# A change to a kernel

A Trainium2 kernel in raw Bass. Each change is traced through the code before it is run; then its result is given, and at the end why.

## The inputs

From the reference program:

~~~python
kernel_name = 'mk_gnn_resnorm_d4_gnn_r8_0e3061'
~~~

The reference program's inputs, by name, type and shape:

~~~text
x: float32 [12500, 128]
src: int32 [200000]
dst: int32 [200000]
edge_attr_128: float32 [200000, 128]
edge_weight: float32 [200000]
L0_gnn_W: float32 [128, 256]
L0_gnn_b: float32 [128]
L1_gnn_W1: float32 [128, 128]
L1_gnn_att_l1: float32 [4, 32]
L1_gnn_att_r1: float32 [4, 32]
L1_gnn_b1: float32 [128]
L1_gnn_W2: float32 [128, 128]
L1_gnn_att_l2: float32 [4, 32]
L1_gnn_att_r2: float32 [4, 32]
L1_gnn_b2: float32 [128]
L2_gnn_ln_gamma: float32 [128]
L2_gnn_ln_beta: float32 [128]
L2_gnn_W1: float32 [128, 256]
L2_gnn_b1: float32 [256]
L2_gnn_W2: float32 [256, 128]
L2_gnn_b2: float32 [128]
L2_gnn_Wt: float32 [128, 128]
L2_gnn_bt: float32 [128]
L3_gnn_W: float32 [128, 128]
L3_gnn_b: float32 [128]
L3_gnn_Wres: float32 [128, 128]
L3_gnn_bres: float32 [128]
~~~

## The kernel

This version passes the check below. Parts that the changes do not touch are left out, as marked.

~~~python
from contextlib import ExitStack
import numpy as np
import concourse.bass as bass
from concourse import mybir
ALU = mybir.AluOpType
ACT = mybir.ActivationFunctionType
AX = mybir.AxisListType
F32 = mybir.dt.float32
BF16 = mybir.dt.bfloat16
I32 = mybir.dt.int32
U32 = mybir.dt.uint32
P = 128
# ... lines 13 to 33 left out
U = 4
ITERS = C // (4 * U)
# ... lines 36 to 38 left out
def wait_again(eng, sem, value):
    if not (isinstance(value, int) and value <= 0):
        eng.wait_ge(sem, value)
class Sems:
    def __init__(self, nc, ctx, phase):
        self.nc, self.ctx, self.phase, self.all = nc, ctx, phase, []
# ... lines 45 to 57 left out
        self.before = [[0] * U for _ in range(4)]
    def wait(self, eng, i, g, chunks=range(U)):
# ... lines 60 to 78 left out
def repeat(ap, n):
    return ap.unsqueeze(1).broadcast_to([ap.shape[0], n, ap.shape[1]])
def build_constants(nc, T):
    with ExitStack() as ctx:
        S = Sems(nc, ctx, "const")
        filled, cut, copied = S("filled"), S("cut"), S("copied")
        with nc.Block() as block:
# ... lines 86 to 104 left out
            def _(dve):
                dve.wait_ge(cut, 6)
                nc.vector.tensor_copy(T.iota_b[:, :], T.iota_i[:, :]).then_inc(copied, 1)
                nc.vector.tensor_scalar(T.iota1_f[:, :], T.iota_i[:, :], 1.0, None, ALU.add).then_inc(copied, 1)
                nc.vector.tensor_copy(T.part_f[:, :], T.part_i[:, :]).then_inc(copied, 1)
                nc.vector.tensor_copy(T.ident_b[:, :], T.ident[:, :]).then_inc(copied, 1)
# ... lines 111 to 114 left out
def build_prepare(nc, T, X):
    with ExitStack() as ctx:
        S = Sems(nc, ctx, "prep")
# ... lines 118 to 126 left out
        ps = [ctx.enter_context(nc.psum_tensor(f"ps_prep{k}", [P, 512], F32)) for k in range(2)]
# ... lines 128 to 210 left out
def build_histogram(nc, T, X):
    with ExitStack() as ctx:
        S = Sems(nc, ctx, "hist")
# ... lines 214 to 223 left out
        ps = [ctx.enter_context(nc.psum_tensor(f"ps_hist{k}", [P, 512], F32)) for k in range(2)]
# ... lines 225 to 234 left out
        with nc.Block() as block:
            @block.vector
            def _(dve):
                def unit(k, i, g, m, n):
                    dve.wait_ge(counted, n + 1)
                    for hot, width, iota, key in ((hot_lo[k], P, wide1, key_lo[k]), (hot_hi[k], NT, wide, key_hi[k])):
                        here = key[:, bass.ds(i, 1), 4 * g:4 * g + m].broadcast_to([P, width, m])
                        ins = nc.vector.tensor_tensor(hot[:, :, 0:m], iota[:, 0:width, 0:m], here, ALU.is_equal)
# ... lines 243 to 245 left out
                nc.vector.tensor_copy(wide1[:, :, :], spread(T.iota1_f[:, :], U)).then_inc(written, 1)
# ... lines 247 to 264 left out
            def _(pe):
                pe.sem_inc(counted, 2)
                for k in range(2):
                    nc.tensor.matmul(ps[k][:, 0:NT], T.ident_b[:, :], T.zero_b[:, 0:NT], start=True, stop=False,
# ... lines 269 to 277 left out
def build_offsets(nc, T):
    with ExitStack() as ctx:
        S = Sems(nc, ctx, "offs")
# ... lines 281 to 288 left out
        pc = ctx.enter_context(nc.psum_tensor("ps_cnt", [P, 512], F32))
        pp = ctx.enter_context(nc.psum_tensor("ps_pre", [P, 512], F32))
        pf = ctx.enter_context(nc.psum_tensor("ps_fst", [P, 512], F32))
        NW = -(-C // 512)
        pt = [ctx.enter_context(nc.psum_tensor(f"ps_til{k}", [P, 512], F32)) for k in range(NW)]
# ... lines 294 to 332 left out
def build_place(nc, T, X, by_src):
# ... lines 334 to 340 left out
    with ExitStack() as ctx:
        S = Sems(nc, ctx, name)
# ... lines 343 to 347 left out
        def sb(n, shape, dt):
            return ctx.enter_context(nc.sbuf_tensor(f"{name}_{n}", shape, dt))
        def pb(n):
            return ctx.enter_context(nc.psum_tensor(f"{name}_{n}", [P, 512], F32))
# ... lines 352 to 373 left out
        with nc.Block() as block:
# ... lines 375 to 419 left out
            def _(act):
                def unit(i, g, m):
                    T.moves.wait_last(act, i, g)
                    nc.scalar.copy(rec[g][:, 0:m, width - 4:width],
                                   meta[:, 4 * g:4 * g + m, bass.ds(i, 1), :].squeeze(2)).then_inc(meta_ready, 1)
                    for j in range(m):
# ... lines 426 to 428 left out
                        nc.scalar.copy(table[j % 2][:, :], ps_table[j % 2][:, 0:NT]).then_inc(table_read, 1)
                turns(act, unit)
            @block.vector
            def _(dve):
                dve.sem_inc(rows_free, 2)
                dve.sem_inc(at_read, 2)
                def front(i, g, m):
# ... lines 436 to 440 left out
                    nc.vector.tensor_tensor(lo_hot[k][:, 0:m, :], repeat(T.iota1_f[:, :], m), spread(lo, P), ALU.is_equal)
                    nc.vector.tensor_tensor(hi_hot[k][:, 0:m, :], repeat(T.iota_b[:, 0:NT], m), spread(hi, NT), ALU.is_equal)
# ... lines 443 to 477 left out
            def _(pe):
# ... lines 479 to 486 left out
                def rows(i, g, m):
                    k = g % 2
                    pe.wait_ge(rows_free, i * 4 + (g + 1))
                    pick = T.ident_b[0:R, bass.ds(i, 1)].broadcast_to([R, P])
# ... lines 491 to 536 left out
def near(i, g, k, depth=4, count=ITERS):
    j, h = i + (g + k) // depth, (g + k) % depth
    return None if isinstance(j, int) and not 0 <= j < count else (j, h)
# ... lines 540 to 543 left out
def build_flags(nc, T, X, by_src):
    name = "fls" if by_src else "fld"
    m, keys, reset = (T.m_src, X.keys_src, X.reset_src) if by_src else (T.m_dst, X.keys_dst, X.reset_dst)
    with ExitStack() as ctx:
        S = Sems(nc, ctx, name)
# ... lines 549 to 556 left out
        ps = [ctx.enter_context(nc.psum_tensor(f"{name}_ps{k}", [P, 512], F32)) for k in range(4)]
# ... lines 558 to 611 left out
def build_max_edges(nc, T, X):
    with ExitStack() as ctx:
        S = Sems(nc, ctx, "mx")
# ... lines 615 to 618 left out
        def sb(n, shape, dt=F32):
            return ctx.enter_context(nc.sbuf_tensor("mx_" + n, shape, dt))
        def pb(n):
            return ctx.enter_context(nc.psum_tensor("mx_" + n, [P, 512], F32))
# ... lines 623 to 627 left out
        hot = [sb(f"hot{k}", [P, U, P]) for k in range(2)]
        ps_x, ps_b, ps_n = ([pb(f"ps_{n}{k}") for k in range(2)] for n in "xbn")
        with nc.Block() as block:
# ... lines 631 to 649 left out
            def _(dve):
# ... lines 651 to 664 left out
                def unit(i, g):
                    if then := near(i, g, 3):
                        take_index(*then)
# ... lines 668 to 676 left out
                    nc.vector.tensor_tensor(hot[g % 2][:, :, :], repeat(T.iota1_f[:, :], U),
                                            spread(T.last_src[:, bass.ds(i * 4 * U + g * U, U)], P),
                                            ALU.is_equal).then_inc(hot_ready, 1)
                    if past := near(i, g, -2):
# ... lines 681 to 685 left out
            def _(act):
                act.dma_start(T.m_dst[:, :, :], X.rec_dst.rearrange("(c p) f -> p c f", p=P)).then_inc(m_in, 16)
                def unit(i, g):
# ... lines 689 to 691 left out
                    nc.scalar.copy(vals[g % 2][:, :], ps_b[g % 2][:, :]).then_inc(vals_ready, 1)
# ... lines 693 to 695 left out
            def _(pe):
# ... lines 697 to 709 left out
                def pick(i, g):
# ... lines 711 to 713 left out
                    for j in range(U):
                        ins = nc.tensor.matmul(ps_n[g % 2][:, j * D:(j + 1) * D], hot[g % 2][:, j, :],
# ... lines 716 to 718 left out
                def unit(i, g):
                    if then := near(i, g, 1):
                        turn(*then)
                    turn_back(i, g)
                    if past := near(i, g, -1):
# ... lines 724 to 728 left out
def build_gat_logits(nc, T, X, name):
    with ExitStack() as ctx:
        S = Sems(nc, ctx, name)
        idx_ready, hot_ready, hot_turned, hot_copied, ar_read, z_ready, pool_step = (S(n) for n in (
            "idx_ready", "hot_ready", "hot_turned", "hot_copied", "ar_read", "z_ready", "pool_step"))
        stored = [S(f"stored{k}") for k in range(4)]
        def sb(n, shape, dt=F32):
            return ctx.enter_context(nc.sbuf_tensor(f"{name}_{n}", shape, dt))
        def pb(n):
            return ctx.enter_context(nc.psum_tensor(f"{name}_{n}", [P, 512], F32))
        idx = [sb(f"idx{k}", [P, U], U32) for k in range(4)]
        rows = [sb(f"rows{k}", [P, U, HEADS, HID + 1]) for k in range(4)]
        hot = [sb(f"hot{k}", [P, U, P]) for k in range(2)]
        hot_t = [sb(f"hot_t{k}", [P, U * P]) for k in range(2)]
        ps_t = [pb(f"ps_t{k}") for k in range(2)]
        ps_a = [pb(f"ps_a{k}") for k in range(2)]
        with nc.Block() as block:
# ... lines 746 to 767 left out
            def _(dve):
# ... lines 769 to 771 left out
                def make_hot(i, g):
                    wait_again(dve, hot_turned, i * 4 + (g - 1))
                    nc.vector.tensor_tensor(hot[g % 2][:, :, :], repeat(T.iota1_f[:, :], U),
                                            spread(T.m_dst[:, bass.ds(i * 4 * U + g * U, U), 2], P),
                                            ALU.is_equal).then_inc(hot_ready, 1)
                for g in range(3):
                    take_index(0, g)
                make_hot(0, 0)
                def unit(i, g):
                    if then := near(i, g, 3):
                        take_index(*then)
                    if then := near(i, g, 1):
                        make_hot(*then)
# ... lines 785 to 791 left out
            def _(act):
                def unit(i, g):
                    act.wait_ge(hot_turned, i * 4 + (g + 1))
                    wait_again(act, ar_read, i * 4 + (g - 1))
                    nc.scalar.copy(hot_t[g % 2][:, :], ps_t[g % 2][:, :]).then_inc(hot_copied, 1)
                turns(act, unit)
            @block.tensor
            def _(pe):
                def turn_hot(i, g):
                    pe.wait_ge(hot_ready, i * 4 + (g + 1))
                    wait_again(pe, hot_copied, i * 4 + (g - 1))
                    for j in range(U):
                        ins = nc.tensor.transpose(ps_t[g % 2][:, j * P:(j + 1) * P], hot[g % 2][:, j, :], T.ident[:, :])
                    ins.then_inc(hot_turned, 1)
                turn_hot(0, 0)
                def unit(i, g):
                    k = g % 2
                    if then := near(i, g, 1):
                        turn_hot(*then)
                    tiles = tiles_of(nc, mybir.EngineType.PE, T.tile_d, i, g)
                    pe.wait_ge(hot_copied, i * 4 + (g + 1))
                    wait_again(pe, z_ready, i * 4 + (g - 1))
                    for j in range(U):
                        ins = nc.tensor.matmul(ps_a[k][:, j * HEADS:(j + 1) * HEADS], hot_t[k][:, j * P:(j + 1) * P],
# ... lines 816 to 820 left out
def build_gat_softmax(nc, T, X, name):
    with ExitStack() as ctx:
        S = Sems(nc, ctx, name)
# ... lines 824 to 826 left out
        def sb(n, shape, dt=F32):
            return ctx.enter_context(nc.sbuf_tensor(f"{name}_{n}", shape, dt))
# ... lines 829 to 835 left out
        ps = [ctx.enter_context(nc.psum_tensor(f"{name}_ps{k}", [P, 512], F32)) for k in range(4)]
        ps_r = ctx.enter_context(nc.psum_tensor(f"{name}_ps_r", [P, 512], F32))
        ps_c = ctx.enter_context(nc.psum_tensor(f"{name}_ps_c", [P, 512], F32))
# ... lines 839 to 931 left out
def build_gat_sums(nc, T, X, name):
    with ExitStack() as ctx:
        S = Sems(nc, ctx, name)
# ... lines 935 to 937 left out
        def sb(n, shape, dt=F32):
            return ctx.enter_context(nc.sbuf_tensor(f"{name}_{n}", shape, dt))
        rows = [sb(f"rows{k}", [P, U * HEADS, HID + 1]) for k in range(4)]
        hot = [sb(f"hot{k}", [P, U, P]) for k in range(4)]
        hx = [sb(f"hx{k}", [P, U * HEADS, HID + 1]) for k in range(4)]
        ps = [[ctx.enter_context(nc.psum_tensor(f"{name}_ps{k}{h}", [P, 512], F32)) for h in range(2)] for k in range(4)]
        def exps(i, g):
            return T.z[:, bass.ds(i * 4 * U + g * U, U), :]
        with nc.Block() as block:
# ... lines 947 to 953 left out
            @block.vector
            def _(dve):
                nc.vector.memset(T.acc[:, :], 0.0).then_inc(cleared, 1)
                found = []
                def tiles(i, g):
                    if g % 2 == 0:
                        found[:] = tiles_of(nc, mybir.EngineType.DVE, T.tile_d, i, g, 2)
                    dve.wait_ge(summed, i * 4 + (g + 1))
                    return found[g % 2 * U:(g % 2 + 1) * U]
                def add(i, g, j, tiles):
                    wait_again(dve, added, i * 16 + (U * g + j))
                    acc = T.acc[:, bass.ds(tiles[j] * ROW, ROW)]
                    nc.vector.tensor_tensor(acc, acc, ps[g][j // 2][:, (j % 2) * ROW:(j % 2 + 1) * ROW], ALU.add)\
                        .then_inc(added, 1)
                def make_hot(i, g, j):
                    key = T.m_dst[:, bass.ds(i * 4 * U + (g * U + j), 2), 2]
                    return nc.vector.tensor_tensor(hot[g][:, j:j + 2, :], repeat(T.iota1_f[:, :], 2), spread(key, P),
                                                   ALU.is_equal)
                dve.wait_ge(cleared, 1)
                def unit(i, g):
                    past = near(i, g, -2)
                    if past:
                        at = tiles(*past)
                        add(*past, 0, at)
                    make_hot(i, g, 0)
                    if past:
                        add(*past, 1, at)
                    make_hot(i, g, 2).then_inc(hot_ready, 1)
                    if past:
                        add(*past, 2, at)
                        add(*past, 3, at)
                turns(dve, unit)
                for g in (2, 3):
                    at = tiles(ITERS - 1, g)
                    for j in range(U):
                        add(ITERS - 1, g, j, at)
            @block.gpsimd
            def _(pool):
                def unit(i, g):
                    wait_again(pool, summed, i * 4 + (g - 3))
                    pool.wait_ge(rows_in[g], i * 16 + 16)
                    nc.gpsimd.tensor_tensor(hx[g][:, :, 0:HID], rows[g][:, :, 0:HID],
                                            spread(exps(i, g).rearrange("p u h -> p (u h)"), HID), ALU.mult)\
                        .then_inc(hx_ready, 1)
                turns(pool, unit)
            @block.scalar
            def _(act):
                def unit(i, g):
                    wait_again(act, summed, i * 4 + (g - 3))
                    nc.scalar.copy(hx[g][:, :, HID], exps(i, g).rearrange("p u h -> p (u h)")).then_inc(ex_ready, 1)
                turns(act, unit)
            @block.tensor
            def _(pe):
                def unit(i, g):
                    n, k = i * 4 + g, g
                    pe.wait_ge(hot_ready, n + 1)
                    pe.wait_ge(ex_ready, n + 1)
                    pe.wait_ge(hx_ready, n + 1)
                    wait_again(pe, added, i * 16 + (4 * (g - 3)))
                    for j in range(U):
                        ins = nc.tensor.matmul(ps[k][j // 2][:, (j % 2) * ROW:(j % 2 + 1) * ROW], hot[k][:, j, :],
                                               hx[k][:, j * HEADS:(j + 1) * HEADS, :].rearrange("p h c -> p (h c)"),
                                               start=True, stop=True)
                    ins.then_inc(summed, 1)
                turns(pe, unit)
        S.clear()
def build_mlp_edges(nc, T, X):
    with ExitStack() as ctx:
        S = Sems(nc, ctx, "ml")
        (idx_ready, hot_ready, hot_turned, hot_copied, own_read, part_ready, in_ready, turned, act_in, hid_ready,
         act_hid, theta_ready, msg_ready, summed, added, pool_step, cleared, widened) = (S(n) for n in (
             "idx_ready", "hot_ready", "hot_turned", "hot_copied", "own_read", "part_ready", "in_ready", "turned",
             "act_in", "hid_ready", "act_hid", "theta_ready", "msg_ready", "summed", "added", "pool_step", "cleared",
             "widened"))
        attr_in = [S(f"attr_in{k}") for k in range(4)]
        def sb(n, shape, dt=F32):
            return ctx.enter_context(nc.sbuf_tensor("ml_" + n, shape, dt))
        def pb(n):
            return ctx.enter_context(nc.psum_tensor("ml_" + n, [P, 512], F32))
        idx = [sb(f"idx{k}", [P, U], U32) for k in range(4)]
# ... lines 1034 to 1045 stand in the diff
        PE_T, DVE_T = mybir.EngineType.PE, mybir.EngineType.DVE
        with nc.Block() as block:
            @block.gpsimd
            def _(pool):
                def unit(i, g):
                    pool.wait_ge(idx_ready, i * 4 + (g + 1))
                    wait_again(pool, msg_ready, i * 4 + (g - 3))
                    pool.sem_inc(pool_step, 1)
                    for j in range(U):
                        pool.indirect_dma_start(rows[g][:, j, :], None, X.h2row[:, :],
                                                bass.IndirectOffsetOnAxis(ap=idx[g][:, j:j + 1], axis=0))\
                            .then_inc(T.moves.sems[g][j], 16)
                turns(pool, unit)
            @block.sync
            def _(sp):
                def unit(i, g):
                    wait_again(sp, turned, i * 4 + (g - 3))
                    a = X.rec_src[bass.ds(i * 4 * U * P + g * U * P, U * P), :]
                    sp.dma_start(attr[g][:, :, :], a.rearrange("(j e) f -> e j f", e=P)[:, :, 0:D]).then_inc(attr_in[g], 16)
                turns(sp, unit)
            @block.vector
            def _(dve):
                nc.vector.memset(T.acc[:, :], 0.0).then_inc(cleared, 1)
                def take_index(i, g):
# ... lines 1070 to 1078 stand in the diff
                    T.moves.wait(dve, i, g)
                    dve.wait_ge(attr_in[g], i * 16 + 16)
                    nc.vector.tensor_tensor(attr[g][:, :, :], attr[g][:, :, :], rows[g][:, :, :], ALU.add)\
                        .then_inc(part_ready, 1)
                    dve.wait_ge(own_read, i * 4 + (g + 1))
                    dve.wait_ge(part_ready, i * 4 + (g + 1))
                    nc.vector.tensor_tensor(attr[g][:, :, :], attr[g][:, :, :],
                                            ps_o[:, :].rearrange("p (j f) -> p j f", f=D), ALU.add).then_inc(in_ready, 1)
                def message(i, g):
                    dve.wait_ge(theta_ready, i * 4 + (g + 1))
                    wait_again(dve, summed, i * 4 + g)
                    nc.vector.tensor_tensor(msg[:, :, :], rows[g][:, :, :],
                                            ps_f[:, :].rearrange("p (j f) -> p j f", f=D), ALU.mult).then_inc(msg_ready, 1)
                def add(i, g):
                    tiles = tiles_of(nc, DVE_T, T.tile_s, i, g)
                    dve.wait_ge(summed, i * 4 + (g + 1))
                    for j in range(U):
                        wait_again(dve, added, i * 16 + (U * g + j))
                        to = T.acc[:, bass.ds(tiles[j] * ROW, D)]
                        nc.vector.tensor_tensor(to, to, ps_s[:, j * D:(j + 1) * D], ALU.add).then_inc(added, 1)
# ... lines 1099 to 1116 stand in the diff
            @block.scalar
            def _(act):
# ... lines 1119 to 1137 stand in the diff
                        wait_again(act, theta_ready, n)
                        nc.scalar.activation(hid[h][:, :], ps_h[h][:, :], ACT.Silu, bias=T.b1c[:, h:h + 1])\
                            .then_inc(act_hid, 1)
                    if then := near(i, g, 1):
                        widen(*then)
                turns(act, unit)
            @block.tensor
# ... lines 1145 to 1153 stand in the diff
                    pe.wait_ge(hot_copied, i * 4 + (g + 1))
                    wait_again(pe, in_ready, i * 4 + g)
                    for j in range(U):
                        ins = nc.tensor.matmul(ps_o[:, j * D:(j + 1) * D], hot_t[g % 2][:, j * P:(j + 1) * P],
                                               T.nodes[:, bass.ds(tiles[j] * D, D)], start=True, stop=True)
                    ins.then_inc(own_read, 1)
                def turn_input(i, g):
                    pe.wait_ge(in_ready, i * 4 + (g + 1))
                    wait_again(pe, act_in, i * 4 + g)
                    for j in range(U):
                        ins = nc.tensor.transpose(ps_x[:, j * P:(j + 1) * P], attr[g][:, j, :], T.ident[:, :])
                    ins.then_inc(turned, 1)
                def hidden(i, g):
                    pe.wait_ge(act_in, i * 4 + (g + 1))
                    for h in range(2):
                        wait_again(pe, act_hid, 2 * (i * 4 + g) + (h - 1))
                        nc.tensor.matmul(ps_h[h][:, :], T.w1[:, h * P:(h + 1) * P], sin[:, :], start=True, stop=True)\
                            .then_inc(hid_ready, 1)
                def theta(i, g):
                    pe.wait_ge(act_hid, 2 * (i * 4 + g) + 2)
                    wait_again(pe, msg_ready, i * 4 + g)
                    nc.tensor.matmul(ps_f[:, :], T.ones_b[0:3, :], T.b2_parts[0:3, :], start=True, stop=False,
                                     skip_group_check=True)
                    for j in range(U):
                        part = ps_f[:, j * D:(j + 1) * D]
                        for h in range(2):
                            ins = nc.tensor.matmul(part, hid[h][:, j * P:(j + 1) * P], T.w2[:, h, :], start=False, stop=(h == 1),
                                                   skip_group_check=True)
                    ins.then_inc(theta_ready, 1)
                def sum_up(i, g):
                    pe.wait_ge(msg_ready, i * 4 + (g + 1))
                    pe.wait_ge(widened, i * 4 + (g + 1))
                    wait_again(pe, added, i * 16 + U * g)
                    for j in range(U):
# ... lines 1188 to 1204 stand in the diff
        T.moves.close(lambda g, j: ITERS)
        S.clear()
def build_gcn_edges(nc, T, X):
    with ExitStack() as ctx:
        S = Sems(nc, ctx, "gc")
        idx_ready, hot_ready, summed, added, pool_step, cleared = (
            S("idx_ready"), S("hot_ready"), S("summed"), S("added"), S("pool_step"), S("cleared"))
        idx = [ctx.enter_context(nc.sbuf_tensor(f"gc_idx{k}", [P, U], U32)) for k in range(4)]
        rows = [ctx.enter_context(nc.sbuf_tensor(f"gc_rows{k}", [P, U, D], F32)) for k in range(4)]
        hot = [ctx.enter_context(nc.sbuf_tensor(f"gc_hot{k}", [P, U, P], F32)) for k in range(2)]
        ps = [ctx.enter_context(nc.psum_tensor(f"gc_ps{k}", [P, 512], F32)) for k in range(2)]
        with nc.Block() as block:
            @block.gpsimd
            def _(pool):
                def unit(i, g):
                    pool.wait_ge(idx_ready, i * 4 + (g + 1))
                    wait_again(pool, summed, i * 4 + (g - 3))
                    pool.sem_inc(pool_step, 1)
                    for j in range(U):
                        pool.indirect_dma_start(rows[g][:, j, :], None, X.h3row[:, :],
                                                bass.IndirectOffsetOnAxis(ap=idx[g][:, j:j + 1], axis=0))\
                            .then_inc(T.moves.sems[g][j], 16)
                turns(pool, unit)
            @block.vector
            def _(dve):
                nc.vector.memset(T.acc[:, :], 0.0).then_inc(cleared, 1)
                def take_index(i, g):
                    T.moves.wait_last(dve, i, g)
                    nc.vector.tensor_copy(idx[g][:, :], T.m_src[:, bass.ds(i * 4 * U + g * U, U), 0]).then_inc(idx_ready, 1)
                def add(i, g):
                    tiles = tiles_of(nc, mybir.EngineType.DVE, T.tile_s, i, g)
                    dve.wait_ge(summed, i * 4 + (g + 1))
                    for j in range(U):
                        wait_again(dve, added, i * 16 + (U * g + j))
                        to = T.acc[:, bass.ds(tiles[j] * ROW, D)]
                        nc.vector.tensor_tensor(to, to, ps[g % 2][:, j * D:(j + 1) * D], ALU.add).then_inc(added, 1)
                for g in range(3):
                    take_index(0, g)
                dve.wait_ge(cleared, 1)
                def unit(i, g):
                    if then := near(i, g, 3):
                        take_index(*then)
                    wait_again(dve, summed, i * 4 + (g - 1))
                    for j in range(U):
                        c = i * 4 * U + (g * U + j)
                        ins = nc.vector.tensor_scalar(hot[g % 2][:, j, :], T.iota1_f[:, :], T.m_src[:, bass.ds(c, 1), 2],
                                                      T.m_src[:, bass.ds(c, 1), 1], ALU.is_equal, ALU.mult)
                    ins.then_inc(hot_ready, 1)
                    if past := near(i, g, -1):
                        add(*past)
                turns(dve, unit)
                add(ITERS - 1, 3)
            @block.tensor
            def _(pe):
                def unit(i, g):
                    pe.wait_ge(hot_ready, i * 4 + (g + 1))
                    wait_again(pe, added, i * 16 + U * (g - 1))
                    for j in range(U):
                        T.moves.wait(pe, i, g, [j])
                        ins = nc.tensor.matmul(ps[g % 2][:, j * D:(j + 1) * D], hot[g % 2][:, j, :], rows[g][:, j, :],
                                               start=True, stop=True)
                    ins.then_inc(summed, 1)
                turns(pe, unit)
        T.moves.close(lambda g, j: ITERS)
        S.clear()
W = 14
NTURN = NT // W
assert NT % W == 0 and W % 2 == 0
WROW = HEADS * (HID + 1)
WCAT = WROW + HEADS
def build_weights(nc, T, X):
    with ExitStack() as ctx:
        S = Sems(nc, ctx, "wt")
        loaded, turned, dve_at = S("loaded"), S("turned"), S("dve_at")
        w0 = ctx.enter_context(nc.sbuf_tensor("wt_w0", [P, 2 * D], F32))
        w = [ctx.enter_context(nc.sbuf_tensor(f"wt_gat{k}", [P, D], F32)) for k in range(2)]
        att = [ctx.enter_context(nc.sbuf_tensor(f"wt_att{k}", [P, D], F32)) for k in range(4)]
        prod = ctx.enter_context(nc.sbuf_tensor("wt_prod", [P, D], F32))
        dots = ctx.enter_context(nc.sbuf_tensor("wt_dots", [P, HEADS], F32))
        b2w = ctx.enter_context(nc.sbuf_tensor("wt_b2w", [3, 3, D], F32))
        b2p = ctx.enter_context(nc.sbuf_tensor("wt_b2p", [3, D], BF16))
        ps = ctx.enter_context(nc.psum_tensor("wt_ps", [P, 512], F32))
# ... lines 1287 to 1297 left out
        with nc.Block() as block:
# ... lines 1299 to 1304 left out
            def _(dve):
# ... lines 1306 to 1327 left out
                link(nc.vector.tensor_copy(T.b2_parts[:, :].rearrange("k (j f) -> k j f", f=D), repeat(b2w[:, 2, :], U)))
# ... lines 1329 to 1337 left out
def build_nodes(nc, T, X, kind):
# ... lines 1339 to 1343 left out
    with ExitStack() as ctx:
        S = Sems(nc, ctx, "n" + kind)
# ... lines 1346 to 1349 left out
        def sb(n, shape, dt=F32):
            return ctx.enter_context(nc.sbuf_tensor(f"n{kind}_{n}", shape, dt))
# ... lines 1352 to 1358 left out
        pa = [ctx.enter_context(nc.psum_tensor(f"n{kind}_pa{k}", [P, 512], F32)) for k in range(2)]
        py = [ctx.enter_context(nc.psum_tensor(f"n{kind}_py{k}", [P, 512], F32)) for k in range(2)]
        def loop(eng, step):
            turns(eng, step, depth=W, count=NTURN)
        with nc.Block() as block:
# ... lines 1364 to 1378 left out
            def _(dve):
# ... lines 1380 to 1436 left out
                def step(i, k):
                    if then := near(i, k, 2, W, NTURN):
                        before(*then)
# ... lines 1440 to 1442 left out
            def _(act):
                if weight is None:
                    return
                def step(i, k):
# ... lines 1447 to 1454 left out
                    nc.scalar.copy(vt[k % 2][:, 0:w], pa[k % 2][:, 0:w]).then_inc(copied, 1)
                loop(act, step)
            @block.tensor
            def _(pe):
# ... lines 1459 to 1469 left out
                def step(i, k):
                    n = i * W + k
                    if then := near(i, k, 1, W, NTURN):
                        turn(*then)
# ... lines 1474 to 1486 left out
def build_norm(nc, T, X, kind):
# ... lines 1488 to 1491 left out
    with ExitStack() as ctx:
        S = Sems(nc, ctx, "m" + kind)
# ... lines 1494 to 1497 left out
        def sb(n, shape, dt=F32):
            return ctx.enter_context(nc.sbuf_tensor(f"m{kind}_{n}", shape, dt))
# ... lines 1500 to 1508 left out
        pa = [ctx.enter_context(nc.psum_tensor(f"m{kind}_pa{k}", [P, 512], F32)) for k in range(2)]
        py = [ctx.enter_context(nc.psum_tensor(f"m{kind}_py{k}", [P, 512], F32)) for k in range(2)]
# ... lines 1511 to 1513 left out
        with nc.Block() as block:
# ... lines 1515 to 1526 left out
            def _(act):
# ... lines 1528 to 1531 left out
                def step(i, k):
# ... lines 1533 to 1535 left out
                    nc.scalar.copy(vt[k % 2][:, :], pa[k % 2][:, 0:P]).then_inc(copied, 1)
                    if past := near(i, k, -3, W, NTURN):
# ... lines 1538 to 1547 left out
            def _(dve):
# ... lines 1549 to 1594 left out
                def step(i, k):
                    norm(i, k)
                    if weight is not None:
                        if past := near(i, k, -2, W, NTURN):
# ... lines 1599 to 1604 left out
            def _(pe):
# ... lines 1606 to 1613 left out
                def step(i, k):
                    n = i * W + k
                    if then := near(i, k, 1, W, NTURN):
                        turn(*then)
# ... lines 1618 to 1628 left out
def build(nc, X):
    with ExitStack() as ctx:
        T = Bag()
        T.moves = Moves(nc, ctx)
        def sb(c, name, shape, dt):
            t = c.enter_context(nc.sbuf_tensor(name, shape, dt))
            return t
        T.ident = sb(ctx, "ident", [P, P], F32)
        T.ident_b = sb(ctx, "ident_b", [P, P], BF16)
        T.ones = sb(ctx, "ones", [P, P], F32)
        T.ones_b = sb(ctx, "ones_b", [P, P], BF16)
        T.iota1_f = sb(ctx, "iota1_f", [P, P], F32)
        T.tile_s = sb(ctx, "tile_s", [1, C], I32)
        T.tile_d = sb(ctx, "tile_d", [1, C], I32)
        T.m_src = sb(ctx, "m_src", [P, C, 4], F32)
        with ExitStack() as sort:
            T.before = sb(sort, "before", [P, P], F32)
# ... lines 1646 to 1677 left out
        T.acc = sb(ctx, "acc", [P, max(NT * ROW, 2 * SLEN)], F32)
        T.cat1 = sb(ctx, "cat1", [P, WCAT], F32)
        T.cat2 = sb(ctx, "cat2", [P, WCAT], F32)
        T.w0t = sb(ctx, "w0t", [P, 2 * D], F32)
        T.w1 = sb(ctx, "w1", [P, 2 * D], F32)
        T.w2 = sb(ctx, "w2", [P, 2, D], F32)
        T.wt = sb(ctx, "wt", [P, D], F32)
        T.w3 = sb(ctx, "w3", [P, D], F32)
        T.wres = sb(ctx, "wres", [P, D], F32)
        T.b1c = sb(ctx, "b1c", [P, 2], F32)
        T.b0r = sb(ctx, "b0r", [1, D], F32)
        T.b2_parts = sb(ctx, "b2_parts", [3, U * D], BF16)
        T.btr = sb(ctx, "btr", [1, D], F32)
        T.b3r = sb(ctx, "b3r", [1, D], F32)
        T.bresr = sb(ctx, "bresr", [1, D], F32)
        T.bg1 = sb(ctx, "bg1", [P, D], F32)
        T.bg2 = sb(ctx, "bg2", [P, D], F32)
        T.gamma = sb(ctx, "gamma", [P, D], F32)
        T.beta = sb(ctx, "beta", [P, D], F32)
        T.stats = sb(ctx, "stats", [P, NT * 6], F32)
# ... lines 1698 to 1721 left out
        T.nodes = sb(ctx, "nodes_b", [P, NT * D], F32)
# ... lines 1723 to 1760 left out
~~~

## The check

Each version is built for the chip and then run in the instruction-level simulator with its race detector on. The run must end, and the outputs must be finite and agree with the reference within bounds. A version can fail by a data race, a semaphore race, a deadlock, NaN or inf, wrong values, a read of memory that it has not written, or a refusal by the build. The simulator fills memory that was never written with NaN and refuses most reads of bytes that still belong to an earlier tile.

## Change 1, to the kernel above

~~~diff
--- before.py
+++ after.py
@@ -1034,12 +1034,12 @@
         rows = [sb(f"rows{k}", [P, U, D]) for k in range(4)]
         attr = [sb(f"attr{k}", [P, U, D]) for k in range(4)]
         hot = [sb(f"hot{k}", [P, U, P]) for k in range(4)]
-        hot_b = [sb(f"hot_b{k}", [P, U, P], BF16) for k in range(2)]
+        hot_b = [sb(f"hot_b{k}", [P, U, P], BF16) for k in range(4)]
         hot_t = [sb(f"hot_t{k}", [P, U * P]) for k in range(2)]
         sin = sb("sin", [P, U * P])
         hid = [sb(f"hid{k}", [P, U * P]) for k in range(2)]
         msg = sb("msg", [P, U, D])
-        ps_t = ctx.enter_context(nc.psum_tensor("ml_ps_t", [P, 2, U * P], BF16))
+        ps_t = ctx.enter_context(nc.psum_tensor("ml_ps_t", [P, 2 * U * P], BF16))
         ps_o, ps_f, ps_s = pb("ps_o"), pb("ps_f"), pb("ps_s")
         ps_x = pb("ps_x")
         ps_h = [pb(f"ps_h{k}") for k in range(2)]
@@ -1070,9 +1070,9 @@
                     T.moves.wait_last(dve, i, g)
                     nc.vector.tensor_copy(idx[g][:, :], T.m_src[:, bass.ds(i * 4 * U + g * U, U), 0]).then_inc(idx_ready, 1)
                 def make_hot(i, g):
-                    wait_again(dve, hot_turned, i * 4 + (g - 1))
-                    wait_again(dve, widened, i * 4 + (g - 1))
-                    nc.vector.tensor_tensor(hot_b[g % 2][:, :, :], repeat(T.iota1_f[:, :], U),
+                    wait_again(dve, hot_turned, i * 4 + (g - 3))
+                    wait_again(dve, widened, i * 4 + (g - 3))
+                    nc.vector.tensor_tensor(hot_b[g][:, :, :], repeat(T.iota1_f[:, :], U),
                                             spread(T.m_src[:, bass.ds(i * 4 * U + g * U, U), 2], P),
                                             ALU.is_equal).then_inc(hot_ready, 1)
                 def sum_input(i, g):
@@ -1099,18 +1099,18 @@
                 for g in range(3):
                     take_index(0, g)
                 dve.wait_ge(cleared, 1)
-                make_hot(0, 0)
-                make_hot(0, 1)
+                for g in range(3):
+                    make_hot(0, g)
                 sum_input(0, 0)
                 def unit(i, g):
                     if then := near(i, g, 3):
                         take_index(*then)
+                    if then := near(i, g, 1):
+                        sum_input(*then)
+                    if then := near(i, g, 3):
+                        make_hot(*then)
                     if past := near(i, g, -1):
                         add(*past)
-                    if then := near(i, g, 1):
-                        sum_input(*then)
-                    if then := near(i, g, 2):
-                        make_hot(*then)
                     message(i, g)
                 turns(dve, unit)
                 add(ITERS - 1, 3)
@@ -1119,19 +1119,20 @@
                 def copy_hot(i, g):
                     act.wait_ge(hot_turned, i * 4 + (g + 1))
                     wait_again(act, own_read, i * 4 + (g - 1))
-                    nc.scalar.copy(hot_t[g % 2][:, :], ps_t[:, g % 2, :]).then_inc(hot_copied, 1)
+                    nc.scalar.copy(hot_t[g % 2][:, :], ps_t[:, 0:U * P]).then_inc(hot_copied, 1)
                 def widen(i, g):
                     act.wait_ge(hot_ready, i * 4 + (g + 1))
                     wait_again(act, summed, i * 4 + (g - 3))
-                    nc.scalar.copy(hot[g][:, :, :], hot_b[g % 2][:, :, :]).then_inc(widened, 1)
+                    nc.scalar.copy(hot[g][:, :, :], hot_b[g][:, :, :]).then_inc(widened, 1)
                 copy_hot(0, 0)
+                copy_hot(0, 1)
                 widen(0, 0)
                 def unit(i, g):
                     n = i * 4 + g
                     act.wait_ge(turned, n + 1)
                     wait_again(act, hid_ready, 2 * n)
                     nc.scalar.activation(sin[:, :], ps_x[:, :], ACT.Silu).then_inc(act_in, 1)
-                    if then := near(i, g, 1):
+                    if then := near(i, g, 2):
                         copy_hot(*then)
                     for h in range(2):
                         act.wait_ge(hid_ready, 2 * n + (h + 1))
@@ -1145,9 +1146,9 @@
             def _(pe):
                 def turn_hot(i, g):
                     pe.wait_ge(hot_ready, i * 4 + (g + 1))
-                    wait_again(pe, hot_copied, i * 4 + (g - 1))
-                    for j in range(U):
-                        ins = nc.tensor.transpose(ps_t[:, g % 2, j * P:(j + 1) * P], hot_b[g % 2][:, j, :], T.ident_b[:, :])
+                    wait_again(pe, hot_copied, i * 4 + g)
+                    for j in range(U):
+                        ins = nc.tensor.transpose(ps_t[:, j * P:(j + 1) * P], hot_b[g][:, j, :], T.ident_b[:, :])
                     ins.then_inc(hot_turned, 1)
                 def read_own(i, g):
                     tiles = tiles_of(nc, PE_T, T.tile_s, i, g)
@@ -1188,17 +1189,17 @@
                         ins = nc.tensor.matmul(ps_s[:, j * D:(j + 1) * D], hot[g][:, j, :], msg[:, j, :], start=True, stop=True)
                     ins.then_inc(summed, 1)
                 turn_hot(0, 0)
+                turn_hot(0, 1)
                 read_own(0, 0)
                 def unit(i, g):
                     turn_input(i, g)
-                    then = near(i, g, 1)
-                    if then:
+                    if then := near(i, g, 1):
+                        read_own(*then)
+                    if then := near(i, g, 2):
                         turn_hot(*then)
+                    hidden(i, g)
                     if past := near(i, g, -1):
                         sum_up(*past)
-                    hidden(i, g)
-                    if then:
-                        read_own(*then)
                     theta(i, g)
                 turns(pe, unit)
                 sum_up(ITERS - 1, 3)
~~~

### Trace

1. The diff, hunk by hunk, with n = 4i+g.
 - Buffers: `hot_b` goes from 2 to 4 slots; `ps_t` goes from `[P, 2, U*P]` to `[P, 2 * U * P]` bf16.
 - `make_hot`: waits on `hot_turned` and `widened` move from g-1 to g-3, slot `hot_b[g]`.
 - DVE order: prologue makes hots 0, 1, 2; a unit is now take_index(n+3), sum_input(n+1), make_hot(n+3), add(n-1), message(n).
 - ACT: `copy_hot` reads `ps_t[:, 0:U * P]`; `widen` reads `hot_b[g]`; prologue adds copy_hot 1; a unit copies n+2.
 - `turn_hot`: waits `hot_copied` at n, writes `ps_t[:, j * P:(j + 1) * P]`, reads `hot_b[g]`.
 - PE order: prologue adds turn_hot 1; a unit is turn_input(n), read_own(n+1), turn_hot(n+2), hidden(n), sum_up(n-1), theta(n).

2. Sizes. U is 4 and P is 128, so `ps_t` has 1024 bf16 elements, 2048 bytes, one PSUM bank as before. The PSUM tensors are ps_t, ps_o, ps_f, ps_s, ps_x and two ps_h: seven of eight banks. The half in use is elements 0 to 511. Each transpose output is 128 contiguous bf16 elements at byte 0, 256, 512 or 768. The Trainium skill's PSUM page says a 2-byte transpose writes pairs as 4-byte words and is right for unit step, even length and a 4-byte start. All three hold. ACT's read is `[128, 512]` bf16 into a `[128, 512]` fp32 `hot_t`, so shapes match. `hot_b` grows by two slots of 4·128·2 = 1024 bytes, 2 KiB per partition. That growth is small, and C, NT and the left-out allocations prevent a total.

3. Can PE overwrite `ps_t` while ACT still reads it, now that one half serves all? turn_hot(n) waits `hot_copied, i * 4 + g`, that is n, met only when copies 0 to n-1 are complete. For n=1 the wait is 1, for n=6 it is 6. copy_hot(n) waits `hot_turned` n+1, incremented by the last transpose; the TensorE page of the Trainium skill states that matmuls complete in program order. Both directions are held, and PE and ACT never touch this bank together.

4. Is a `hot_b` slot rewritten too early? make_hot(m) writes slot m%4, whose previous user was m-4. That user's transpose brings `hot_turned` to m-3 and its widening brings `widened` to m-3. The waits are exactly those: m=4 waits for 1 and 1, m=9 for 6 and 6. For m=0..3 the constants are at most 0 and the slots are fresh. Each slot is written by DVE before its readers: turn_hot(n) and widen(n) both wait `hot_ready` n+1. The old DVE write m-4 is finished too, since its reader waited for it.

5. Does the early copy damage `hot_t`? copy_hot(n+2) writes `hot_t[n%2]`. Its wait, with own index m=n+2, is `own_read` at m-1 = n+1, so read_own(n) has finished. read_own(n+1) reads the other slot after `hot_copied` n+2. For copy_hot(0,1) the wait is 0 and slot 1 is unused. This closes.

6. Every item must be produced once. make_hot: 0, 1, 2 then n+3. turn_hot and copy_hot: 0, 1 then n+2. widen, sum_input and read_own: 0 then n+1. In the last iteration, `near(i, g, 2)` at g=2 gives j=ITERS and returns None for an integer i; at g=1 it gives (ITERS-1, 3). At a register i it always returns a pair, so the final trip must be peeled. `turns` is left out, but the old DVE unit already used distances 3 and 2 through it, so new distance 2 on ACT and PE asks for no other span than the passing distance 1 did: both can reach only i+1.

7. Prologue by hand. DVE issues hots 0 to 2, then its first add in sum_input(0) once the rows and attr have landed, then waits `own_read` 1. PE transposes hot 0 (hot_turned 1), then needs `hot_copied` 1. ACT copy_hot 0 gives it. PE transposes hot 1 (hot_turned 2), then read_own(0) runs with `hot_copied` 1 and gives own_read 1. ACT copies 1 after hot_turned 2, with no own_read wait, then widens 0. DVE finishes in_ready 1. No ring here.

8. Unit 0. PE turn_input(0) needs in_ready 1. read_own(1) needs hot_copied 2 (given) and in_ready 1. turn_hot(2) needs hot_ready 3 (given) and hot_copied 2. ACT makes act_in 1, then copy_hot(2) needs hot_turned 3 and own_read 1, both given before PE reaches hidden(0). DVE sum_input(1) needs own_read 2, given by read_own(1). make_hot(3) has no positive wait. message(0) needs theta_ready 1; theta(0) needs act_hid 2, which ACT reaches through hidden(0).

9. A middle unit, n=5. Could moving `add` behind sum_input and `sum_up` behind hidden close a ring?
 - PE: turn_input(5) needs in_ready 6, from DVE unit 4. read_own(6) needs hot_copied 7, from copy_hot(6) in ACT unit 4. turn_hot(7) needs hot_ready 8, from make_hot(7) in DVE unit 4, and hot_copied 7. hidden(5) needs act_in 6, from ACT unit 5's start. sum_up(4) needs msg_ready 5 (DVE unit 4), widened 5 (widen(4), ACT unit 3) and added 16 (add(3), DVE unit 4 before message(4)). theta(5) needs act_hid 12.
 - ACT: copy_hot(7) needs hot_turned 8 and own_read 6, both issued before hidden(5). The activations need hid_ready 11 and 12 and theta_ready 5. widen(6) needs hot_ready 7 and summed 3.
 - DVE: sum_input(6) needs own_read 7, from PE ahead of sum_up. make_hot(8) needs hot_turned 5 and widened 5, old. add(4) needs summed 5, from sum_up(4) ahead of theta(5). message(5) needs theta_ready 6 and summed 5.
 Each need points to an earlier unit or an earlier place in the same one, so there is no ring.

10. Gather side. Pool unit m waits msg_ready m-3. sum_input(6) needs gather 6, hence msg_ready 3, long past. take_index(8) waits on gather 4, which needs msg_ready 1. The body of `Moves` is left out, but the order of take_index before sum_input is unchanged. attr refill m waits turned m-3; sum_input(6) needs refill 6 and so turned 3.

11. Other buffers under the new order. `ps_o`: read_own(n+1) waits in_ready n+1, so sum_input(n) has read it. `ps_s`: sum_up(n-1) waits added 4(n-1), so add(n-2) is complete. `msg`: message(n) waits summed n. `hot[g]`: widen(m) waits summed m-3, freeing slot m-4. `ps_x`, `sin`, `ps_h`, `hid` and `ps_f` keep their waits: act_in n, hid_ready 2n, act_hid 2n+h-1, theta_ready n, msg_ready n.

12. Tail. PE unit last issues sum_up(last-1) and theta(last); DVE adds last-1 and messages last; then sum_up(last) and add(last) match. Each semaphore still has one incrementing engine and the same total, so `S.clear()` meets the same final counts.

13. Weighing. No ring, early overwrite or illegal operand was found. The riskiest access is the single-half `ps_t` rewrite in turn_hot(n+2), closed by `wait_again(pe, hot_copied, i * 4 + g)`. What remains uncertain is only the unseen SBUF total against 2 KiB. The forecast is a pass.

Verdict before the run: it passes the check (chance of passing: 94 in 100).

### Result

The version passed the check.

## Why change 1 passed

A near version failed with a data race:

~~~text
PsumBankConflict: PSUM bank conflict (core 0): Activation READ(ml_ps_t) and the earlier PE WRITE(ml_ps_t) both use PSUM bank 0, partitions 0-31, and nothing orders them: the earlier instruction is PE instruction #31043 and engine Activation is only synchronized with PE instructions through #31039.
Prior Instruction I-19096 :  PE Matmult out=[dt.bfloat16@ml_ps_t_set+896:[[1024, 128], [1, 128]]] in=[dt.bfloat16@ident_b_set:[[128, 128], [1, 128]], dt.bfloat16@ml_hot_b1_set+384:[[512, 128], [1, 128]]] start_tensor_calc=True stop_tensor_calc=True is_transpose=True tile_size=(128, 128) tile_position=(0, 0)  update:S[ml_hot_turned]++1
[cut]
~~~

From that version to this one:

~~~diff
--- before.py
+++ after.py
@@ -1040,5 +1040,5 @@
         hid = [sb(f"hid{k}", [P, U * P]) for k in range(2)]
         msg = sb("msg", [P, U, D])
-        ps_t = ctx.enter_context(nc.psum_tensor("ml_ps_t", [P, 2, U * P], BF16))
+        ps_t = ctx.enter_context(nc.psum_tensor("ml_ps_t", [P, 2 * U * P], BF16))
         ps_o, ps_f, ps_s = pb("ps_o"), pb("ps_f"), pb("ps_s")
         ps_x = pb("ps_x")
@@ -1120,5 +1120,5 @@
                     act.wait_ge(hot_turned, i * 4 + (g + 1))
                     wait_again(act, own_read, i * 4 + (g - 1))
-                    nc.scalar.copy(hot_t[g % 2][:, :], ps_t[:, g % 2, :]).then_inc(hot_copied, 1)
+                    nc.scalar.copy(hot_t[g % 2][:, :], ps_t[:, 0:U * P]).then_inc(hot_copied, 1)
                 def widen(i, g):
                     act.wait_ge(hot_ready, i * 4 + (g + 1))
@@ -1147,7 +1147,7 @@
                 def turn_hot(i, g):
                     pe.wait_ge(hot_ready, i * 4 + (g + 1))
-                    wait_again(pe, hot_copied, i * 4 + (g - 1))
-                    for j in range(U):
-                        ins = nc.tensor.transpose(ps_t[:, g % 2, j * P:(j + 1) * P], hot_b[g][:, j, :], T.ident_b[:, :])
+                    wait_again(pe, hot_copied, i * 4 + g)
+                    for j in range(U):
+                        ins = nc.tensor.transpose(ps_t[:, j * P:(j + 1) * P], hot_b[g][:, j, :], T.ident_b[:, :])
                     ins.then_inc(hot_turned, 1)
                 def read_own(i, g):
~~~

The easiest place to break is the PE prologue. `turn_hot(0, 1)` now stands before `read_own(0, 0)`, so PE can transpose hot 1 while Activation still copies hot 0 out of `ps_t`, which is one 2 KiB bank. With m = 1, `wait_again(pe, hot_copied, i * 4 + g)` demands 1, so the copy has finished.

The near version waited for `i * 4 + (g - 1)`, which is 0 for m = 1 and emits no wait. Its transposes used the other half of the same bank. The message shows output `ml_ps_t_set+896`, that is 512 + 3·128, from `ml_hot_b1_set+384`: the fourth transpose of a g = 1 unit. PE #31043 lies four past #31039, the last one Activation had waited for. That fits the prologue pair `turn_hot(0, 1)` against `copy_hot(0, 0)` (likely; the copy's arguments are cut).

The rule comes from the message and the Trainium skill's PSUM page: two engines need ordering per bank and quadrant, even at disjoint columns.

The kernel before the change had the same weak wait and two halves. There `read_own(n)`, with `pe.wait_ge(hot_copied, i * 4 + (g + 1))`, preceded `turn_hot(n+1)`. In the new loop `read_own(n+1)` likewise precedes `turn_hot(n+2)`, so the stronger wait decides only in the prologue. Using one half makes that wait necessary for the data too.

On a chip. No chip run of this version is shown, and a pass in the simulator leaves that open.

The trace in hindsight. The forecast was right. Steps 3 and 7 decided it: step 3 gives the wait as n, and step 7 applies it to the prologue, where hot 1 needs `hot_copied` 1. Step 13 places the risk at `turn_hot(n+2)`, where `read_own(n+1)` already waits for n+2 copies; the wait decides at `turn_hot(0, 1)`. Step 2 left the SBUF total open, step 6 rested on the left-out `turns` and step 10 on the left-out `Moves`. The pass settles that the build found space and that the simulator met no fault in those parts.

To carry over. When a PE write into a PSUM bank and quadrant that another engine reads is moved ahead of a step whose wait covered it, check the prologue's wait by bank and not by half: unless something else orders the two, the writer must wait for the copy just before it.
